# A change to a kernel

A Trainium2 kernel in raw Bass. Each change is traced through the code before it is run; then its result is given, and at the end why.

## The inputs

From the reference program:

~~~python
kernel_name = 'mk_decoder_preln_d1_seqx_r8_9c7a1d'
~~~

The reference program's inputs, by name, type and shape:

~~~text
x: float32 [4, 512, 128]
ctx_768: float32 [4, 32, 96]
L0_attn_W_q: float32 [128, 128]
L0_attn_W_dkv: float32 [128, 32]
L0_attn_W_uk: float32 [32, 128]
L0_attn_W_uv: float32 [32, 128]
L0_attn_W_o: float32 [128, 128]
L0_attn_ln_gamma: float32 [32]
L0_attn_ln_beta: float32 [32]
L0_xattn_Wq: float32 [128, 512]
L0_xattn_Wk: float32 [96, 512]
L0_xattn_Wv: float32 [96, 512]
L0_xattn_Wo: float32 [512, 128]
L0_xattn_bo: float32 [128]
L0_ffn_w_gate: float32 [352, 128]
L0_ffn_w_up: float32 [352, 128]
L0_ffn_w_down: float32 [128, 352]
~~~

## The kernel

This version passes the check below. Parts that the changes do not touch are left out, as marked.

~~~python
import concourse.bass as bass
from concourse import mybir
from contextlib import ExitStack
B, S, DM = 4, 512, 128
P = 128
NT = S // P
H, HD = 16, 8
LAT = 32
NG, GH = 4, 4
XH, XD, XK, CW = 8, 64, 32, 96
XI = XH * XD
FF = 352
BLK = 16
FFB = FF // BLK
WALL = 3 * P + 3 * P + FF
R = 4
RX = R + 1
G2 = 2
EPS = 1e-5
SCALE = float(HD) ** -0.5
XSCALE = float(XD) ** -0.5
ROUND = 1.5 * 2.0 ** 22
BIT_DOWN = 1.0 - 2.0 ** -24
NEG = -1.0e30
SPLIT = 6 * HD
Q_PARTS = [(0, 3), (0, 2), (0, 1)]
K_PARTS = [(0, 0, 0), (1, 1), (2,)]
OFF = [0, 512, 1024, 896]
MX_BANK, PV_BANK = 4, 7
NSLOT = B * NG
STAGGER = 2
LEAD = 6
LAST = (B - 1) * NT
SPACE = 2 * RX * P + R * (9 * P + 4 * XH * XK + 3 * FF + 3 * P)
MAX_STEPS = [((0, 3),), ((0, 4),), ((0, 5), (0, 6)), ((0, 7), (0, 8)), ((0, 9),), ((0, 10), (0, 11)), (), ((1, 0),),
             ((1, 1),), ((1, 2),)]
PAIR_STEPS = [((0, 2),), (), ((0, 3),), ((0, 4),), ((0, 5),), (), (), ((1, 0),), ((1, 1),), ()]
SCORE_STEPS = [0, 1, 3, 5, 6, 8]
MASK_STEPS = [4, 9]
HALF = 64
TWO_MINUS_ONES = -(1.0 + 0xBF80 * 2.0 ** -23)
MAX_PARTS, MAX_ROWS = 6, 7
WHEN = {"stats": (0, 0), "rstd": (0, 0), "xn": (0, 2), "xnT": (0, 3), "lat": (0, 4), "lat_stats": (0, 8),
# ... lines 44 to 47 left out
VALUES_IN = (1, 0)
def value_steps(n):
    if n < NSLOT - 2:
        return (5, 7, 8, 9, 9, 10, 11)
    return (2, 4, 5, 7, 8, 9, 9) if n < NSLOT - 1 else (0, 1, 2, 3, 3, 4, 4)
def value_work(n, u, steps):
    work = []
    for m in (n - 2, n - 1):
        if 0 <= m < NSLOT:
            work += [(m, i) for i in steps if 10 * (m + 1) + value_steps(m)[i] == 10 * n + u]
    return work
EARLY = 8
SET_UP = [(1, 1), (1, 4), (1, 8)]
MAX_UNITS = [(3, 0, 0, 1), (3, 1, 0, 1), (3, 0, 1, 1), (3, 1, 1, 1), (2, 0, 0, 1), (2, 1, 0, 1), (2, 0, 1, 1),
             (2, 1, 1, 1), (1, 0, 0, 2), (1, 1, 0, 2), (0, 0, 0, 2), (0, 1, 0, 2)]
def decoder_layer(nc, x, ctx_768, L0_attn_W_q, L0_attn_W_dkv, L0_attn_W_uk, L0_attn_W_uv, L0_attn_W_o,
# ... lines 64 to 66 left out
    ALU, ACT, AX = mybir.AluOpType, mybir.ActivationFunctionType, mybir.AxisListType
    parts_dram = nc.dram_tensor("parts_dram", (2, 6, H * HD, S), bf16).ap()
    ctx = ExitStack()
    with ctx:
        def sb(name, shape, dt=f32):
            return ctx.enter_context(nc.sbuf_tensor(name, shape, dt))
        def pb(name, cols=512, dt=f32):
            return ctx.enter_context(nc.psum_tensor(name, [P, cols], dt))
# ... lines 75 to 89 left out
        def early(shape):
            return carve("early", shape)
        def late(shape):
            return carve("late", shape)
        def sem(name):
            return ctx.enter_context(nc.semaphore(name))
# ... lines 96 to 101 left out
        wo = sb("wo", [P, DM])
# ... lines 103 to 125 left out
        ident = sb("ident", [P, P])
# ... lines 127 to 131 left out
        xin = sb("xin", [P, B, NT, DM])
# ... lines 133 to 158 left out
        attT = late([P, R, P])
        x1 = late([P, R, DM])
        x1b = late([P, RX, DM])
        stats2 = sb("stats2", [P, R, 6])
        mv2 = sb("mv2", [P, R, 2])
# ... lines 164 to 174 left out
        x2 = late([P, RX, DM])
        stats3 = sb("stats3", [P, R, 6])
        mv3 = sb("mv3", [P, R, 2])
# ... lines 178 to 192 left out
        outr = sb("outr", [P, NT, DM])
# ... lines 194 to 198 left out
        banks = misc + stp + mxp + [pvp]
        def bank_of(k, side):
            return side if k < LAST else 2 + k % NT
# ... lines 202 to 214 left out
        stored = [sem(f"stored{t}") for t in range(NT)]
        def wait(eng, name, value):
            if not isinstance(value, int):
                eng.wait_ge(s[name], value)
                eng.nop(nofuse=True)
            elif value > 0:
                eng.wait_ge(s[name], value)
        def blocks(ap):
            return ap.rearrange("p (a c) -> p a c", c=BLK)
        def spread(ap, n):
            return ap.unsqueeze(2).to_broadcast([P, ap.shape[1], n])
        def rope_sum(eng, ops, b, side):
            n = 2 * b + side
            wait(eng, "turned_d", n + 1)
            ops.tensor_tensor(roped[:, side, :], turned[:, side, 0, :], turned[:, side, 1, :], ALU.add)\
                .then_inc(s["roped_d"], 1)
        def part_rest(eng, ops, b, side):
            n = 2 * b + side
            wait(eng, "high_d", n + 1)
            ops.tensor_tensor(rest[:, side, :], roped[:, side, :], parts[:, side, 0, :], ALU.subtract)\
                .then_inc(s["rest_d"], 1)
        def part_low(eng, ops, b, side):
            n = 2 * b + side
            wait(eng, "mid_d", n + 1)
            ops.tensor_tensor(parts[:, side, 2, :], rest[:, side, :], parts[:, side, 1, :], ALU.subtract)\
                .then_inc(s["low_d"], 1)
        block = ctx.enter_context(nc.Block())
        def in_range(k):
            return 0 <= k < NSLOT
        def row_work(n, u):
            work = []
            for k in range(B * NT):
                first = 10 * (k + 5) if k < LAST else 10 * (LAST + 5) - LEAD + STAGGER * (k - LAST)
                at = 10 * n + u - first
                if 0 <= at < 40:
                    work.append(("abcd"[at // 10], k, at % 10))
            return sorted(work, key=lambda w: ("dcab".index(w[0]), w[1]))
        @block.sync
        def _(sp):
            def load_x(b):
                sp.dma_start(xin[:, b, :, :], x[b].rearrange("(t p) n -> p t n", p=P)).then_inc(x_loaded[b], 16)
            def store_parts(b, side):
# ... lines 257 to 260 left out
                for n, lot in enumerate((Q_PARTS, K_PARTS)[side]):
# ... lines 262 to 265 left out
                    else:
                        src = parts[:, side, n:n + 1, :].to_broadcast([P, width, S])
                    sp.dma_start(dst, src).then_inc(s["parts_stored" + str(side)], 16)
                    at += width
            def load_stacks(b, half):
                wait(sp, "st_mm", 6 * (NG * b - 2 + 2 * half))
                if b == 0:
                    wait(sp, "ones_ready", 2)
                for side, stack in ((0, qs), (1, ks)):
                    wait(sp, "parts_stored" + str(side), 48 * (b + 1))
                    src = parts_dram[side].rearrange("a (d h) n -> (a d) h n", h=H)
                    for r in range(2):
                        sp.dma_start(stack[HALF * r:HALF * r + SPLIT, 4 * half:4 * half + 4, :],
                                     src[:, 8 * half + r:8 * half + 8:2, :])\
                            .then_inc(s[("q_half", "k_half")[side] + str(half)], 16)
            def place_max(n):
                wait(sp, "nrows_d", n + 1)
                c = GH // 2 * (n % NG)
                for r in range(2):
                    sp.dma_start(qs[HALF * r + SPLIT:HALF * r + SPLIT + 2, c:c + GH // 2, :],
                                 nrows[GH * r:GH * r + GH, :]).then_inc(s["nrows_placed"], 16)
            def store(k):
                wait(sp, "outr_d", k + 1)
                b, t = k // NT, k % NT
                sp.dma_start(out0[b, t * P:(t + 1) * P, :], outr[:, t, :]).then_inc(stored[t], 16)
            load_x(0)
            sp.dma_start(wdkv[:, :], L0_attn_W_dkv).then_inc(s["attn_w_loaded"], 16)
# ... lines 293 to 296 left out
            for dst, src in ((context[:, :], ctx_768.rearrange("b k c -> (b k) c")), (xwq[:, :], L0_xattn_Wq),
                             (xwk[:, :], L0_xattn_Wk), (xwv[:, :], L0_xattn_Wv),
                             (xwo[:, :, :], L0_xattn_Wo.rearrange("(c p) n -> p c n", p=P)),
                             (bo[:, :], L0_xattn_bo.rearrange("(a n) -> a n", a=1).to_broadcast([P, DM]))):
                sp.dma_start(dst, src).then_inc(s["xattn_w_loaded"], 16)
            for at, src in ((0, L0_ffn_w_gate), (3 * P, L0_ffn_w_up)):
                sp.dma_start(wraw[:, at:at + 2 * P].rearrange("p (c k) -> p c k", c=2),
                             src[0:2 * P].rearrange("(c p) k -> p c k", p=P)).then_inc(s["ffn_w_loaded"], 16)
                sp.dma_start(wraw[0:FF - 2 * P, at + 2 * P:at + 3 * P], src[2 * P:FF]).then_inc(s["ffn_w_loaded"], 16)
            sp.dma_start(wraw[:, 6 * P:WALL], L0_ffn_w_down).then_inc(s["ffn_w_loaded"], 16)
            store_parts(0, 0)
# ... lines 308 to 325 left out
            for t in range(NT):
                sp.wait_ge(stored[t], 16 * B)
        @block.gpsimd
        def _(pool):
# ... lines 330 to 336 left out
            g.memset(causal[:, :], 0.0).then_inc(s["consts_ready"], 1)
            pool.wait_ge(s["consts_ready"], 1)
            for m in (ident, identb):
                g.affine_select(out=m[:, :], in_=m[:, :], compare_op=ALU.not_equal, fill=1.0, base=0,
# ... lines 341 to 343 left out
            g.memset(latT[:, :], 0.0).then_inc(s["consts_ready"], 1)
            def rstd_of(mv, var, rstd, name, sl, n):
                wait(pool, "mv" + name, n + 1)
                g.tensor_scalar(var[:, sl], mv[:, sl, 1], EPS, None, ALU.add).then_inc(s["var" + name], 1)
                wait(pool, "var" + name, n + 1)
                g.tensor_tensor(rstd[:, sl], var[:, sl], halfneg[:, sl], ALU.pow).then_inc(s["rstd" + name], 1)
            def mask_probs(n, pair):
                wait(pool, "probs_d", 6 * n + 3 * pair + 3)
                for j in range(NT):
                    m = probs[n % 2][:, 2 * pair:2 * pair + 2, OFF[j]:OFF[j] + P]
                    last = g.affine_select(out=m, in_=m, compare_op=ALU.is_ge, fill=0.0, base=0,
                                           pattern=[[0, 2], [1, P]], channel_multiplier=-1)
                last.then_inc(s["masked_d"], 1)
            def stage_a(k, u):
                r = k % R
                if u == 5:
                    rstd_of(mv2, var2, rstd2, "2_d", slice(r, r + 1), k)
                    wait(pool, "x1_d", k + 1)
                    wait(pool, "x2_d", k - RX + 1)
                    g.tensor_tensor(x1b[:, k % RX, :], x1[:, r, :], bo[:, :], ALU.add).then_inc(s["x1b_d"], 1)
            def stage_b(k, u):
                r = k % R
                if u == 4:
                    wait(pool, "xrden_d", k + 1)
                    wait(pool, "xprobT_mm", k - R + 1)
                    g.tensor_tensor(xprob[:, r, :].rearrange("p (h k) -> p h k", k=XK), xexp[:, r, :, :],
                                    spread(xrden[:, r, :], XK), ALU.mult).then_inc(s["xprob_d"], 1)
                if u == 7:
                    rstd_of(mv3, var3, rstd3, "3_d", slice(r, r + 1), k)
                if u == 9:
                    wait(pool, "recipx_d", k + 1)
                    wait(pool, "dqx_d", k - R + 1)
                    g.tensor_tensor(blocks(normx[:, r, :]), blocks(xn3[:, r, :]), spread(recipx[:, r, :], BLK),
                                    ALU.mult).then_inc(s["normx_d"], 1)
            def finish_fp4(norm, expo, scale, dst, sum_name, round_name, dq_name, n):
                wait(pool, sum_name, n + 1)
                g.tensor_tensor(norm, norm, expo, ALU.subtract).then_inc(s[round_name], 1)
                wait(pool, round_name, n + 1)
                g.tensor_tensor(blocks(dst), blocks(norm), spread(scale, BLK), ALU.mult).then_inc(s[dq_name], 1)
            def stage_c(k, u):
                r = k % R
                if u == 0:
                    wait(pool, "dqxT_mm", k - R + 1)
                    finish_fp4(normx[:, r, :], expx[:, r, :], scalex[:, r, :], dqx[:, r, :], "sumx_d", "roundx_d",
                               "dqx_d", k)
                if u == 7:
                    wait(pool, "reciph_d", k + 1)
                    g.tensor_tensor(blocks(tanh[:, r, :]), blocks(hid[:, r, :]), spread(reciph[:, r, :], BLK),
                                    ALU.mult).then_inc(s["normh_d"], 1)
                if u == 9:
                    finish_fp4(tanh[:, r, :], gated[:, r, :], scaleh[:, r, :], hid[:, r, :], "sumh_d", "roundh_d",
                               "dqh_d", k)
            def project(b, g_, u):
                if (g_, u) == WHEN["rstd"]:
                    rstd_of(mv1, var1, rstd1, "1_d", slice(0, NT), b)
                if (g_, u) == WHEN["lat_rstd"]:
                    rstd_of(mvl, varl, rstdl, "l_d", slice(0, NT), b)
                if (g_, u) == WHEN["sum0"]:
                    rope_sum(pool, g, b, 0)
                if (g_, u) == WHEN["rest0"]:
                    part_rest(pool, g, b, 0)
                if (g_, u) == WHEN["sum1"]:
                    rope_sum(pool, g, b, 1)
                if (g_, u) == WHEN["low0"]:
                    part_low(pool, g, b, 0)
                if (g_, u) == WHEN["rest1"]:
                    part_rest(pool, g, b, 1)
                if (g_, u) == WHEN["low1"]:
                    part_low(pool, g, b, 1)
            def weights():
                pool.wait_ge(s["w_recip"], 1)
                g.tensor_tensor(blocks(wnorm[:, :]), blocks(wraw[:, :]), spread(wrecip[:, :], BLK), ALU.mult)\
                    .then_inc(s["w_norm"], 1)
                finish_fp4(wnorm[:, :], wexp[:, :], wscale[:, :], wraw[:, :], "w_sum", "w_round", "w_dq", 0)
            project(0, *WHEN["rstd"])
            project(0, *WHEN["lat_rstd"])
            pool.wait_ge(s["latn_d"], 1)
            g.memset(kx[:, :, :, :], 0.0)
            g.memset(vx[:, :, :, :], 0.0).then_inc(s["cross_ready"], 1)
# ... lines 423 to 435 left out
        def _(act):
            def copy(dst, src, scale=1.0):
                return nc.scalar.activation(dst, src, ACT.Copy, scale=scale)
            for dst, src in ((gamma[:, :], L0_attn_ln_gamma.rearrange("(p a) -> p a", a=1)),
                             (beta[:, :], L0_attn_ln_beta.rearrange("(p a) -> p a", a=1)),
                             (cos[:, :], rope_cos), (sin[:, :], rope_sin), (wo[:, :], L0_attn_W_o)):
                act.dma_start(dst, src).then_inc(s["attn_w_loaded"], 16)
            def high_part(b, side):
                n = 2 * b + side
                wait(act, "roped_d", n + 1)
                wait(act, "parts_stored" + str(side), 48 * b)
                copy(parts[:, side, 0, :], roped[:, side, :]).then_inc(s["high_d"], 1)
            def mid_part(b, side):
                n = 2 * b + side
                wait(act, "rest_d", n + 1)
                copy(parts[:, side, 1, :], rest[:, side, :]).then_inc(s["mid_d"], 1)
            def project(b, g, u):
                if (g, u) == WHEN["xnT"]:
                    act.wait_ge(s["xnT_mm"], b + 1)
                    copy(xnT[:, :], misc[0][:, :]).then_inc(s["xnT_d"], 1)
                if (g, u) == WHEN["lat"]:
                    act.wait_ge(s["lat_mm"], b + 1)
                    wait(act, "latn_d", b)
                    copy(lat[:, :, :], misc[0][:, 0:NT * LAT].rearrange("p (t l) -> p t l", l=LAT))\
                        .then_inc(s["lat_d"], 1)
                if (g, u) == WHEN["latT"]:
                    act.wait_ge(s["latT_mm"], b + 1)
                    wait(act, "v_mm", b)
                    nc.scalar.activation(latT[0:LAT, :], misc[0][0:LAT, :], ACT.Identity, bias=beta[:, :],
                                         scale=gamma[:, :]).then_inc(s["latT_d"], 1)
                for side in range(2):
                    if (g, u) == WHEN[f"swap{side}"]:
                        act.wait_ge(s["cos_d"], 2 * b + side + 1)
                        wait(act, "low_d", 2 * b + side - 1)
                        copy(turned[0:P // 2, side, 1, :], banks[MX_BANK][P // 2:P, :])
                        copy(turned[P // 2:P, side, 1, :], banks[MX_BANK][0:P // 2, :]).then_inc(s["swapped_d"], 1)
                if (g, u) == WHEN["high0"]:
                    high_part(b, 0)
                if (g, u) == WHEN["mid0"]:
                    mid_part(b, 0)
                if (g, u) == WHEN["high1"]:
                    high_part(b, 1)
                if (g, u) == WHEN["mid1"]:
                    mid_part(b, 1)
            def values_in(b):
                act.wait_ge(s["v_mm"], b + 1)
                wait(act, "pv_mm", NG * b)
                copy(va[:, :, :, 0:HD], misc[0][:, :].rearrange("p (t h d) -> p t h d", t=NT, d=HD))\
                    .then_inc(s["va_d"], 1)
            def set_up(step):
                m = misc[(step + 1) % 2]
                act.wait_ge(s["set_mm"], step + 1)
                if step == 0:
                    copy(contextT[:, :], m[0:CW, 0:P]).then_inc(s["set_evac"], 1)
                elif step in (1, 2):
                    src = m[:, :].rearrange("p (c k) -> p c k", c=XI // P)
                    dst = (kx, vx)[step - 1]
                    copy(dst[0:XD, 0, :, :], src[0:XD])
                    copy(dst[XD:P, 1, :, :], src[XD:P]).then_inc(s["set_evac"], 1)
                elif step == 3:
                    copy(xwqT[:, :, :], m[:, :].rearrange("p (c k) -> p c k", c=XI // P)).then_inc(s["set_evac"], 1)
                elif step in (4, 5):
                    for i in range(4):
# ... lines 499 to 501 left out
                elif step in (6, 7):
                    copy(vwo[:, step - 6, :, :], m[:, :].rearrange("p (b n) -> p b n", b=B)).then_inc(s["set_evac"], 1)
                elif step in (8, 9):
                    copy(wguT[:, step - 8, :], m[:, 0:FF]).then_inc(s["set_evac"], 1)
                else:
                    copy(wdT[:, 0:2, :], m[:, 0:2 * P].rearrange("p (c n) -> p c n", c=2))
                    copy(wdT[0:FF - 2 * P, 2, :], m[0:FF - 2 * P, 2 * P:3 * P]).then_inc(s["set_evac"], 1)
            def exp_unit(n, u):
                act.wait_ge(s["st_mm"], 6 * n + u + 1)
                if u == 0:
                    wait(act, "pv_mm", n - 1)
                pair, k = u // 3, u % 3
                w = (512, 512, 256)[k]
                nc.scalar.activation(probs[n % 2][:, 2 * pair:2 * pair + 2, 512 * k:512 * k + w],
                                     st2[:, :].rearrange("p (h q) -> p h q", h=2)[:, :, 0:w], ACT.Exp, scale=SCALE)\
                    .then_inc(s["probs_d"], 1)
            def max_rows(n):
                act.wait_ge(s["nrows_mm"], n + 1)
                wait(act, "nrows_placed", 32 * n)
                copy(nrows[:, :], banks[MX_BANK + 2][0:2 * GH, 0:S // 2].bitcast(bf16)).then_inc(s["nrows_d"], 1)
            def values_out(n):
                act.wait_ge(s["pv_mm"], n + 1)
                wait(act, "oTT_mm", n - 1)
                copy(oT[:, n % G2, :], pvp[:, :]).then_inc(s["oT_d"], 1)
            def stage_a(k, u):
                r = k % R
                if u == 2:
                    act.wait_ge(s["attT_mm"], k + 1)
                    wait(act, "o_mm", k - R + 1)
                    copy(attT[:, r, :], banks[bank_of(k, 0)][:, 0:P]).then_inc(s["attT_d"], 1)
                if u == 9:
                    act.wait_ge(s["xn2T_mm"], k + 1)
                    wait(act, "sim_mm", k - R + 1)
                    copy(xn2T[:, r, :], banks[bank_of(k, 0)][:, 0:P]).then_inc(s["xn2T_d"], 1)
            def stage_b(k, u):
                r = k % R
                if u == 2:
                    act.wait_ge(s["xsh_d"], k + 1)
                    wait(act, "xprob_d", k - R + 1)
                    nc.scalar.activation(xexp[:, r, :, :], xsh[:, r, :, :], ACT.Exp).then_inc(s["xexp_d"], 1)
                if u == 5:
                    act.wait_ge(s["xprobT_mm"], k + 1)
                    wait(act, "xo_mm", k - R + 1)
                    copy(xprobT[:, r, :], banks[bank_of(k, 0)][:, 0:2 * P]).then_inc(s["xprobT_d"], 1)
            def stage_c(k, u):
                r = k % R
                if u == 3:
                    act.wait_ge(s["dqxT_mm"], k + 1)
                    wait(act, "up_mm", k - R + 1)
                    copy(dqxT[:, r, :], banks[bank_of(k, 1)][:, 0:P]).then_inc(s["dqxT_d"], 1)
                if u == 4:
                    act.wait_ge(s["gate_mm"], k + 1)
                    wait(act, "dqh_d", k - R + 1)
                    nc.scalar.activation(tanh[:, r, :], banks[bank_of(k, 1)][:, 0:FF], ACT.Tanh, scale=0.5)\
                        .then_inc(s["tanh_d"], 1)
            def stage_d(k, u):
                r = k % R
                if u == 1:
                    act.wait_ge(s["dqhT_mm"], k + 1)
                    wait(act, "down_mm", k - R + 1)
                    copy(dqhT[:, r, 0:2 * P], banks[bank_of(k, 1)][:, 0:2 * P])
                    copy(dqhT[0:FF - 2 * P, r, 2 * P:3 * P], banks[bank_of(k, 1)][0:FF - 2 * P, 2 * P:3 * P])\
                        .then_inc(s["dqhT_d"], 1)
            act.wait_ge(s["consts_ready"], 1)
            nc.scalar.activation(warm[:, :], halfneg[:, :], ACT.Exp)
            copy(ks[HALF + 32:P, :, :].rearrange("p c n -> p (c n)"),
                 halfneg[HALF + 32:P, 0:1].to_broadcast([32, H // 2 * S]), 2.0).then_inc(s["ones_ready"], 1)
            act.wait_ge(s["attn_w_loaded"], 16 * 9)
            act.wait_ge(s["consts_ready"], 2)
            for name in ("xnT", "lat", "swap0", "latT", "high0", "swap1", "mid0"):
# ... lines 572 to 600 left out
        def _(dve):
            v = nc.vector
            def row_stats(src, stats, mv, name, tiles, n, places=None):
                for t, at in zip(tiles, places or tiles):
                    last = v.bn_stats(stats[:, t, :], src[:, at, :])
                last.then_inc(s["stats" + name], 1)
                wait(dve, "stats" + name, n + 1)
                for t in tiles:
                    last = v.bn_aggr(mv[:, t, :], stats[:, t, :])
                last.then_inc(s["mv" + name], 1)
            def norm_rows(src, dst, mv, rstd, name, tiles, n, done, places=None):
                wait(dve, "rstd" + name, n + 1)
                for t, at in zip(tiles, places or tiles):
                    last = v.tensor_scalar(dst[:, t, :], src[:, at, :], mv[:, t, 0:1], rstd[:, t:t + 1],
                                           ALU.subtract, ALU.mult)
                last.then_inc(s[done], 1)
            def block_scale(src, scale, recip, max_name, scale_name, recip_name, n):
                v.tensor_reduce(scale, blocks(src), axis=AX.X, op=ALU.max, apply_absolute_value=True)\
                    .then_inc(s[max_name], 1)
                wait(dve, max_name, n + 1)
                v.tensor_scalar(scale, scale, 1.0 / 6.0, 1e-12, ALU.mult, ALU.max).then_inc(s[scale_name], 1)
                wait(dve, scale_name, n + 1)
                v.reciprocal(recip, scale).then_inc(s[recip_name], 1)
            def round_fp4(norm, expo, norm_name, exp_name, clamp_name, sum_name, n):
                wait(dve, norm_name, n + 1)
                v.tensor_scalar(expo.bitcast(i32), norm.bitcast(i32), 0x7F800000, None, ALU.bitwise_and)\
                    .then_inc(s[exp_name], 1)
                wait(dve, exp_name, n + 1)
                v.tensor_scalar(expo, expo, 1.0, ROUND, ALU.max, ALU.mult).then_inc(s[clamp_name], 1)
                wait(dve, clamp_name, n + 1)
                v.scalar_tensor_tensor(norm, norm, BIT_DOWN, expo, ALU.mult, ALU.add).then_inc(s[sum_name], 1)
            def turn_cos(b, side):
                n = 2 * b + side
                dve.wait_ge(s["rope_mm"], n + 1)
                wait(dve, "low_d", n - 1)
                v.tensor_tensor(turned[:, side, 0, :], banks[MX_BANK][:, :], cos[:, :], ALU.mult)\
                    .then_inc(s["cos_d"], 1)
            def turn_sin(b, side):
                n = 2 * b + side
                dve.wait_ge(s["swapped_d"], n + 1)
                v.tensor_tensor(turned[:, side, 1, :], turned[:, side, 1, :], sin[:, :], ALU.mult)\
                    .then_inc(s["turned_d"], 1)
            def project(b, g, u):
                if (g, u) == WHEN["stats"]:
                    dve.wait_ge(x_loaded[b], 16)
                    row_stats(xin[:, b], stats1, mv1, "1_d", range(NT), b)
                if (g, u) == WHEN["xn"]:
                    wait(dve, "xnT_mm", b)
                    norm_rows(xin[:, b], xn, mv1, rstd1, "1_d", range(NT), b, "xn_d")
                if (g, u) == WHEN["lat_stats"]:
                    dve.wait_ge(s["lat_d"], b + 1)
                    row_stats(lat, statsl, mvl, "l_d", range(NT), b)
                if (g, u) == WHEN["latn"]:
                    wait(dve, "latT_mm", b)
                    norm_rows(lat, latn, mvl, rstdl, "l_d", range(NT), b, "latn_d")
                for side in range(2):
                    if (g, u) == WHEN[f"cos{side}"]:
                        turn_cos(b, side)
                    if (g, u) == WHEN[f"sin{side}"]:
                        turn_sin(b, side)
            def sorted_weights():
                for dst, src in ((wq, wq_in), (wuk, wuk_in)):
                    last = v.tensor_copy(dst[:, :].rearrange("p (d h) -> p d h", d=HD),
                                         src[:, :].rearrange("p (h d) -> p d h", d=HD))
                last.then_inc(s["w_sorted"], 1)
            def weights():
                dve.wait_ge(s["ffn_w_loaded"], 16 * 5)
                block_scale(wraw[:, :], wscale[:, :], wrecip[:, :], "w_max", "w_scale", "w_recip", 0)
                round_fp4(wnorm[:, :], wexp[:, :], "w_norm", "w_exp", "w_clamp", "w_sum", 0)
            def max_unit(n, m):
                dve.wait_ge(s["mx_mm"], 12 * n + m + 1)
                if m == 0:
                    wait(dve, "nlow_d", n)
                i, r, c, k = MAX_UNITS[m]
                w = P * (i + 1)
                wait(dve, "rmax_d", 12 * n + m - 1)
                for e in range(k):
                    last = v.tensor_tensor_reduce(out=summed[:, m % 2, e * w:(e + 1) * w],
                                                  in0=mxp[m % 3][:, e * w:(e + 1) * w], in1=causal[:, S - w:S],
                                                  scale=1.0, scalar=NEG, op0=ALU.add, op1=ALU.max,
                                                  accum_out=rmax[:, i, r, c + e:c + e + 1])
                last.then_inc(s["rmax_d"], 1)
            def max_parts(n):
                dve.wait_ge(s["rmax_d"], 12 * (n + 1))
                wait(dve, "nrows_mm", n)
                v.tensor_copy(nparts[:, :, :, 0, :], rmax[:, :, :, :]).then_inc(s["nhigh_d"], 1)
                dve.wait_ge(s["nhigh_d"], n + 1)
                v.tensor_tensor(nparts[:, :, :, 1, :], rmax[:, :, :, :], nparts[:, :, :, 0, :], ALU.subtract)\
                    .then_inc(s["nlow_d"], 1)
            def normalise(n):
                b, g = n // NG, n % NG
                dve.wait_ge(s["oTT_mm"], n + 1)
                o = pvp[:, :].rearrange("p (t h c) -> p t h c", t=NT, c=32)
                v.reciprocal(rsum[:, n % G2, :].rearrange("p (t h) -> p t h", t=NT), o[:, :, :, HD])\
                    .then_inc(s["rsum_d"], 1)
                dve.wait_ge(s["rsum_d"], n + 1)
                wait(dve, "attT_mm", NT * (b - 1))
                total = rsum[:, n % G2, :].rearrange("p (t h) -> p t h", t=NT).unsqueeze(3)
                v.tensor_tensor(att[:, b % G2, :, GH * g:GH * g + GH, :], o[:, :, :, 0:HD],
                                total.to_broadcast([P, NT, GH, HD]), ALU.mult).then_inc(s["att_d"], 1)
            def stage_a(k, u):
                r = k % R
                if u == 4:
                    dve.wait_ge(s["o_mm"], k + 1)
                    wait(dve, "x1b_d", k - R + 1)
                    v.tensor_tensor(x1[:, r, :], banks[bank_of(k, 0)][:, 0:DM], xin[:, k // NT, k % NT, :], ALU.add)\
                        .then_inc(s["x1_d"], 1)
                    dve.wait_ge(s["x1_d"], k + 1)
                    row_stats(x1, stats2, mv2, "2_d", [r], k)
                if u == 7:
                    wait(dve, "xn2T_mm", k - R + 1)
                    norm_rows(x1, xn2, mv2, rstd2, "2_d", [r], k, "xn2_d")
            def stage_b(k, u):
                r = k % R
                if u == 1:
                    dve.wait_ge(s["sim_mm"], k + 1)
                    sim = banks[bank_of(k, 0)][:, 0:XH * XK].rearrange("p (h k) -> p h k", k=XK)
                    v.tensor_reduce(xmax[:, r, :], sim, axis=AX.X, op=ALU.max).then_inc(s["xmax_d"], 1)
                    dve.wait_ge(s["xmax_d"], k + 1)
                    wait(dve, "xexp_d", k - R + 1)
                    v.tensor_tensor(xsh[:, r, :, :], sim, spread(xmax[:, r, :], XK), ALU.subtract)\
                        .then_inc(s["xsh_d"], 1)
                if u == 3:
                    dve.wait_ge(s["xexp_d"], k + 1)
                    v.tensor_reduce(xden[:, r, :], xexp[:, r, :, :], axis=AX.X, op=ALU.add).then_inc(s["xden_d"], 1)
                    dve.wait_ge(s["xden_d"], k + 1)
                    wait(dve, "xprob_d", k - R + 1)
                    v.reciprocal(xrden[:, r, :], xden[:, r, :]).then_inc(s["xrden_d"], 1)
                if u == 7:
                    dve.wait_ge(s["xo_mm"], k + 1)
                    dve.wait_ge(s["x1b_d"], k + 1)
                    wait(dve, "outr_d", k - RX + 1)
                    v.tensor_tensor(x2[:, k % RX, :], banks[bank_of(k, 0)][:, 0:DM], x1b[:, k % RX, :], ALU.add).then_inc(s["x2_d"], 1)
                    dve.wait_ge(s["x2_d"], k + 1)
                    row_stats(x2, stats3, mv3, "3_d", [r], k, [k % RX])
                if u == 9:
                    wait(dve, "normx_d", k - R + 1)
                    norm_rows(x2, xn3, mv3, rstd3, "3_d", [r], k, "xn3_d", [k % RX])
                    wait(dve, "xn3_d", k + 1)
                    wait(dve, "dqx_d", k - R + 1)
                    block_scale(xn3[:, r, :], scalex[:, r, :], recipx[:, r, :], "maxx_d", "scalex_d", "recipx_d", k)
            def stage_c(k, u):
                r = k % R
                if u == 0:
                    wait(dve, "roundx_d", k - R + 1)
                    round_fp4(normx[:, r, :], expx[:, r, :], "normx_d", "expx_d", "clampx_d", "sumx_d", k)
                if u == 5:
                    dve.wait_ge(s["tanh_d"], k + 1)
                    wait(dve, "roundh_d", k - R + 1)
                    v.scalar_tensor_tensor(gated[:, r, :], tanh[:, r, :], 1.0, banks[bank_of(k, 1)][:, 0:FF], ALU.add, ALU.mult)\
                        .then_inc(s["gated_d"], 1)
                if u == 6:
                    dve.wait_ge(s["up_mm"], k + 1)
                    wait(dve, "dqhT_mm", k - R + 1)
                    v.scalar_tensor_tensor(hid[:, r, :], gated[:, r, :], 0.5, banks[bank_of(k, 1)][:, 0:FF], ALU.mult, ALU.mult)\
                        .then_inc(s["hid_d"], 1)
                    dve.wait_ge(s["hid_d"], k + 1)
                    wait(dve, "dqh_d", k - R + 1)
                    block_scale(hid[:, r, :], scaleh[:, r, :], reciph[:, r, :], "maxh_d", "scaleh_d", "reciph_d", k)
                if u == 8:
                    round_fp4(tanh[:, r, :], gated[:, r, :], "normh_d", "exph_d", "clamph_d", "sumh_d", k)
            def stage_d(k, u):
                if u == 2:
                    dve.wait_ge(s["down_mm"], k + 1)
                    if k >= NT:
                        dve.wait_ge(stored[k % NT], 16 * (k // NT))
                    v.tensor_tensor(outr[:, k % NT, :], banks[bank_of(k, 1)][:, 0:DM], x2[:, k % RX, :], ALU.add)\
                        .then_inc(s["outr_d"], 1)
            v.memset(ks[32:HALF, :, :].rearrange("p c n -> p (c n)").bitcast(f32), TWO_MINUS_ONES)                .then_inc(s["ones_ready"], 1)
            project(0, *WHEN["stats"])
            project(0, *WHEN["xn"])
            v.memset(va[:, :, :, :], 0.0).then_inc(s["va_ready"], 1)
            dve.wait_ge(s["va_ready"], 1)
            v.memset(va[:, :, :, HD:HD + 1], 1.0).then_inc(s["va_ready"], 1)
# ... lines 775 to 786 left out
            weights()
            for m in range(12):
                max_unit(0, m)
            max_parts(0)
            for m in range(3):
                max_unit(1, m)
            stages = {"a": stage_a, "b": stage_b, "c": stage_c, "d": stage_d}
            for n in range(NSLOT + 5):
                b, g = n // NG, n % NG
                for u in range(10):
                    if u == MAX_PARTS and in_range(n + 1):
                        max_parts(n + 1)
                    for m, _ in value_work(n, u, (6,)):
                        normalise(m)
                    for stage, k, step in row_work(n, u):
                        stages[stage](k, step)
                    if b < B - 1:
                        project(b + 1, g, u)
                    for ahead, m in MAX_STEPS[u]:
                        if in_range(n + 1 + ahead):
                            max_unit(n + 1 + ahead, m)
        @block.tensor
        def _(pe):
            mm, tr = nc.tensor.matmul, nc.tensor.transpose
            reader = [None, None] + 2 * [("probs_d", 6 * NSLOT)] + 4 * [None]
            def claim(bank, name, count):
                if reader[bank]:
                    wait(pe, *reader[bank])
                reader[bank] = (name, count)
                return banks[bank]
            def project(b, g, u):
                if (g, u) == WHEN["xnT"]:
                    pe.wait_ge(s["xn_d"], b + 1)
                    m = claim(0, "xnT_d", b + 1)
                    for t in range(NT):
                        last = tr(m[:, t * P:(t + 1) * P], xn[:, t, :], ident[:, :])
                    last.then_inc(s["xnT_mm"], 1)
                if (g, u) == WHEN["lat"]:
                    pe.wait_ge(s["xnT_d"], b + 1)
                    m = claim(0, "lat_d", b + 1)
                    for t in range(NT):
                        last = mm(m[:, t * LAT:(t + 1) * LAT], xnT[:, t * P:(t + 1) * P], wdkv[:, :],
                                  start=True, stop=True)
                    last.then_inc(s["lat_mm"], 1)
                if (g, u) == WHEN["latT"]:
                    pe.wait_ge(s["latn_d"], b + 1)
                    m = claim(0, "latT_d", b + 1)
                    for t in range(NT):
                        last = tr(m[0:LAT, t * P:(t + 1) * P], latn[:, t, :], ident[:, :])
                    last.then_inc(s["latT_mm"], 1)
                for side in range(2):
                    if (g, u) == WHEN[f"cos{side}"]:
                        m = claim(MX_BANK, "swapped_d", 2 * b + side + 1)
                        if side == 1:
                            pe.wait_ge(s["latT_d"], b + 1)
                        mm(m[:, :], (wq, wuk)[side][:, :], (xnT, latT)[side][:, :], start=True, stop=True)\
                            .then_inc(s["rope_mm"], 1)
            def values_in(b):
                pe.wait_ge(s["latT_d"], b + 1)
                m = claim(0, "va_d", b + 1)
                for t in range(NT):
                    last = mm(m[:, t * P:(t + 1) * P], latT[:, t * P:(t + 1) * P], wuv[:, :], start=True, stop=True)
                last.then_inc(s["v_mm"], 1)
# ... lines 850 to 903 left out
            def max_rows(n):
                pe.wait_ge(s["nlow_d"], n + 1)
                m = claim(MX_BANK + 2, "nrows_d", n + 1)[0:2 * GH, 0:S // 2].bitcast(bf16)
                for t in range(NT):
                    last = tr(m[:, t * P:(t + 1) * P], nparts[:, t, :, :, :].rearrange("p r a h -> p (r a h)"),
                              identb[:, :])
                last.then_inc(s["nrows_mm"], 1)
            def score_unit(n, u):
                if u == 0:
                    pe.wait_ge(s["nrows_placed"], 32 * (n + 1))
                wait(pe, "probs_d", 6 * n + u)
                pair, k = u // 3, u % 3
                c = GH // 2 * (n % NG) + pair
                for j, at in (((0, 0),), ((1, 0), (3, 384)), ((2, 0),))[k]:
                    for r in range(2):
                        rows = slice(HALF * r, HALF * r + SPLIT + 2)
                        last = mm(stp[r][:, at:at + S - P * j], ks[rows, c, j * P:(j + 1) * P], qs[rows, c, j * P:S],
                                  start=True, stop=True)
                last.then_inc(s["st_mm"], 1)
            def values(n, j):
                if j == 0:
                    pe.wait_ge(s["masked_d"], 2 * (n + 1))
                    pe.wait_ge(s["va_d"], n // NG + 1)
                    claim(PV_BANK, "oT_d", n + 1)
                for i in range(GH):
                    last = mm(pvp[32 * i:32 * i + 32, j * P:S], va[:, j, GH * (n % NG) + i, :],
                              probs[n % 2][:, i, OFF[j]:OFF[j] + S - P * j], start=(j == 0), stop=(j == NT - 1),
                              tile_position=(0, 32 * i))
                if j == NT - 1:
                    last.then_inc(s["pv_mm"], 1)
            def values_turned(n):
                pe.wait_ge(s["oT_d"], n + 1)
                m = claim(PV_BANK, "att_d", n + 1)
                for t in range(NT):
                    last = tr(m[:, t * P:(t + 1) * P], oT[:, n % G2, t * P:(t + 1) * P], ident[:, :])
                last.then_inc(s["oTT_mm"], 1)
            def stage_a(k, u):
                r, b, t = k % R, k // NT, k % NT
                if u == 2:
                    pe.wait_ge(s["att_d"], NG * (b + 1))
                    m = claim(bank_of(k, 0), "attT_d", k + 1)
                    tr(m[:, 0:P], att[:, b % G2, t, :, :].rearrange("p h d -> p (h d)"), ident[:, :])\
                        .then_inc(s["attT_mm"], 1)
                if u == 4:
                    pe.wait_ge(s["attT_d"], k + 1)
                    m = claim(bank_of(k, 0), "x1_d", k + 1)
                    mm(m[:, 0:DM], attT[:, r, :], wo[:, :], start=True, stop=True).then_inc(s["o_mm"], 1)
                if u == 9:
                    pe.wait_ge(s["xn2_d"], k + 1)
                    m = claim(bank_of(k, 0), "xn2T_d", k + 1)
                    tr(m[:, 0:P], xn2[:, r, :], ident[:, :]).then_inc(s["xn2T_mm"], 1)
            def stage_b(k, u):
                r, b = k % R, k // NT
                if u == 1:
                    pe.wait_ge(s["xn2T_d"], k + 1)
                    m = claim(bank_of(k, 0), "xsh_d", k + 1)
                    mm(m[:, 0:XH * XK], xn2T[:, r, :], wqk[:, b, :, :].rearrange("p h k -> p (h k)"),
                       start=True, stop=True).then_inc(s["sim_mm"], 1)
                if u == 5:
                    pe.wait_ge(s["xprob_d"], k + 1)
                    m = claim(bank_of(k, 0), "xprobT_d", k + 1)
                    for c in range(2):
                        last = tr(m[:, c * P:(c + 1) * P], xprob[:, r, c * P:(c + 1) * P], ident[:, :])
                    last.then_inc(s["xprobT_mm"], 1)
                if u == 7:
                    pe.wait_ge(s["xprobT_d"], k + 1)
                    m = claim(bank_of(k, 0), "x2_d", k + 1)
                    for c in range(2):
                        last = mm(m[:, 0:DM], xprobT[:, r, c * P:(c + 1) * P], vwo[:, c, b, :],
                                  start=(c == 0), stop=(c == 1))
                    last.then_inc(s["xo_mm"], 1)
            def stage_c(k, u):
                r = k % R
                if u == 3:
                    pe.wait_ge(s["dqx_d"], k + 1)
                    m = claim(bank_of(k, 1), "dqxT_d", k + 1)
                    tr(m[:, 0:P], dqx[:, r, :], ident[:, :]).then_inc(s["dqxT_mm"], 1)
                if u == 4:
                    pe.wait_ge(s["dqxT_d"], k + 1)
                    m = claim(bank_of(k, 1), "gated_d", k + 1)
                    mm(m[:, 0:FF], dqxT[:, r, :], wguT[:, 0, :], start=True, stop=True).then_inc(s["gate_mm"], 1)
                if u == 6:
                    m = claim(bank_of(k, 1), "hid_d", k + 1)
                    mm(m[:, 0:FF], dqxT[:, r, :], wguT[:, 1, :], start=True, stop=True).then_inc(s["up_mm"], 1)
            def stage_d(k, u):
                if u == 1:
                    pe.wait_ge(s["dqh_d"], k + 1)
                    m = claim(bank_of(k, 1), "dqhT_d", k + 1)
                    for c in range(3):
                        w = min(P, FF - c * P)
                        last = tr(m[0:w, c * P:(c + 1) * P], hid[:, k % R, c * P:c * P + w], ident[:, :])
                    last.then_inc(s["dqhT_mm"], 1)
                if u == 2:
                    pe.wait_ge(s["dqhT_d"], k + 1)
                    m = claim(bank_of(k, 1), "outr_d", k + 1)
                    for c in range(3):
                        w = min(P, FF - c * P)
                        last = mm(m[:, 0:DM], dqhT[0:w, k % R, c * P:(c + 1) * P], wdT[0:w, c, :],
                                  start=(c == 0), stop=(c == 2))
                    last.then_inc(s["down_mm"], 1)
            pe.wait_ge(s["consts_ready"], 2)
            project(0, *WHEN["xnT"])
            pe.wait_ge(s["attn_w_loaded"], 16 * 9)
            project(0, *WHEN["lat"])
            pe.wait_ge(s["w_sorted"], 1)
# ... lines 1009 to 1042 left out
_INS = ['x', 'ctx_768', 'L0_attn_W_q', 'L0_attn_W_dkv', 'L0_attn_W_uk', 'L0_attn_W_uv', 'L0_attn_W_o',
        'L0_attn_ln_gamma', 'L0_attn_ln_beta', 'L0_xattn_Wq', 'L0_xattn_Wk', 'L0_xattn_Wv', 'L0_xattn_Wo',
        'L0_xattn_bo', 'L0_ffn_w_gate', 'L0_ffn_w_up', 'L0_ffn_w_down']
def rope_tables():
    import numpy as np
    half = HD // 2
    inv_freq = (np.float32(1.0) / np.power(np.float32(10000.0), np.arange(half, dtype=np.float32) / np.float32(half)))
    angles = np.arange(S, dtype=np.float32)[None, :] * inv_freq.astype(np.float32)[:, None]
    rows = np.arange(H * HD) // H % half
    sign = np.where(np.arange(H * HD) < H * half, -1, 1).astype(np.float32)[:, None]
    return np.cos(angles).astype(np.float32)[rows], sign * np.sin(angles).astype(np.float32)[rows]
def kernel(**inputs):
# ... lines 1055 to 1061 left out
    for name, a in [(n, inputs[n]) for n in _INS] + [("rope_cos", cos), ("rope_sin", sin)]:
        a = _np.ascontiguousarray(a)
        arrays[f"in_{name}"] = a
        args[name] = nc.dram_tensor(f"in_{name}", a.shape, _mybir.dt.from_np(a.dtype), kind="ExternalInput").ap()
    args["out0"] = nc.dram_tensor("out_0", (B, S, DM), _mybir.dt.float32, kind="ExternalOutput").ap()
# ... lines 1067 to 1070 left out
~~~

## The check

Each version is built for the chip and then run in the instruction-level simulator with its race detector on. The run must end, and the outputs must be finite and agree with the reference within bounds. A version can fail by a data race, a semaphore race, a deadlock, NaN or inf, wrong values, a read of memory that it has not written, or a refusal by the build. The simulator fills memory that was never written with NaN and refuses most reads of bytes that still belong to an earlier tile.

## Change 1, to the kernel above

~~~diff
--- before.py
+++ after.py
@@ -359,7 +359,7 @@
                 if u == 5:
                     rstd_of(mv2, var2, rstd2, "2_d", slice(r, r + 1), k)
                     wait(pool, "x1_d", k + 1)
-                    wait(pool, "x2_d", k - RX + 1)
+                    wait(pool, "xo_mm", k - RX + 1)
                     g.tensor_tensor(x1b[:, k % RX, :], x1[:, r, :], bo[:, :], ALU.add).then_inc(s["x1b_d"], 1)
             def stage_b(k, u):
                 r = k % R
@@ -529,6 +529,11 @@
                     act.wait_ge(s["attT_mm"], k + 1)
                     wait(act, "o_mm", k - R + 1)
                     copy(attT[:, r, :], banks[bank_of(k, 0)][:, 0:P]).then_inc(s["attT_d"], 1)
+                if u == 4:
+                    act.wait_ge(s["stats2_d"], k + 1)
+                    wait(act, "x1b_d", k - R + 1)
+                    wait(act, "xn2_d", k - R + 1)
+                    copy(x1[:, r, :], banks[bank_of(k, 0)][:, 0:DM]).then_inc(s["x1_d"], 1)
                 if u == 9:
                     act.wait_ge(s["xn2T_mm"], k + 1)
                     wait(act, "sim_mm", k - R + 1)
@@ -543,6 +548,11 @@
                     act.wait_ge(s["xprobT_mm"], k + 1)
                     wait(act, "xo_mm", k - R + 1)
                     copy(xprobT[:, r, :], banks[bank_of(k, 0)][:, 0:2 * P]).then_inc(s["xprobT_d"], 1)
+                if u == 7:
+                    act.wait_ge(s["stats3_d"], k + 1)
+                    wait(act, "xn3_d", k - RX + 1)
+                    wait(act, "down_mm", k - RX + 1)
+                    copy(x2[:, k % RX, :], banks[bank_of(k, 0)][:, 0:DM]).then_inc(s["x2_d"], 1)
             def stage_c(k, u):
                 r = k % R
                 if u == 3:
@@ -562,6 +572,11 @@
                     copy(dqhT[:, r, 0:2 * P], banks[bank_of(k, 1)][:, 0:2 * P])
                     copy(dqhT[0:FF - 2 * P, r, 2 * P:3 * P], banks[bank_of(k, 1)][0:FF - 2 * P, 2 * P:3 * P])\
                         .then_inc(s["dqhT_d"], 1)
+                if u == 2:
+                    act.wait_ge(s["down_mm"], k + 1)
+                    if k >= NT:
+                        act.wait_ge(stored[k % NT], 16 * (k // NT))
+                    copy(outr[:, k % NT, :], banks[bank_of(k, 1)][:, 0:DM]).then_inc(s["outr_d"], 1)
             act.wait_ge(s["consts_ready"], 1)
             nc.scalar.activation(warm[:, :], halfneg[:, :], ACT.Exp)
             copy(ks[HALF + 32:P, :, :].rearrange("p c n -> p (c n)"),
@@ -608,6 +623,10 @@
                 for t in tiles:
                     last = v.bn_aggr(mv[:, t, :], stats[:, t, :])
                 last.then_inc(s["mv" + name], 1)
+            def psum_stats(src, stats, mv, name, r, n):
+                v.bn_stats(stats[:, r, :], src).then_inc(s["stats" + name], 1)
+                wait(dve, "stats" + name, n + 1)
+                v.bn_aggr(mv[:, r, :], stats[:, r, :]).then_inc(s["mv" + name], 1)
             def norm_rows(src, dst, mv, rstd, name, tiles, n, done, places=None):
                 wait(dve, "rstd" + name, n + 1)
                 for t, at in zip(tiles, places or tiles):
@@ -702,12 +721,9 @@
                 r = k % R
                 if u == 4:
                     dve.wait_ge(s["o_mm"], k + 1)
-                    wait(dve, "x1b_d", k - R + 1)
-                    v.tensor_tensor(x1[:, r, :], banks[bank_of(k, 0)][:, 0:DM], xin[:, k // NT, k % NT, :], ALU.add)\
-                        .then_inc(s["x1_d"], 1)
-                    dve.wait_ge(s["x1_d"], k + 1)
-                    row_stats(x1, stats2, mv2, "2_d", [r], k)
+                    psum_stats(banks[bank_of(k, 0)][:, 0:DM], stats2, mv2, "2_d", r, k)
                 if u == 7:
+                    wait(dve, "x1_d", k + 1)
                     wait(dve, "xn2T_mm", k - R + 1)
                     norm_rows(x1, xn2, mv2, rstd2, "2_d", [r], k, "xn2_d")
             def stage_b(k, u):
@@ -728,12 +744,9 @@
                     v.reciprocal(xrden[:, r, :], xden[:, r, :]).then_inc(s["xrden_d"], 1)
                 if u == 7:
                     dve.wait_ge(s["xo_mm"], k + 1)
-                    dve.wait_ge(s["x1b_d"], k + 1)
-                    wait(dve, "outr_d", k - RX + 1)
-                    v.tensor_tensor(x2[:, k % RX, :], banks[bank_of(k, 0)][:, 0:DM], x1b[:, k % RX, :], ALU.add).then_inc(s["x2_d"], 1)
-                    dve.wait_ge(s["x2_d"], k + 1)
-                    row_stats(x2, stats3, mv3, "3_d", [r], k, [k % RX])
+                    psum_stats(banks[bank_of(k, 0)][:, 0:DM], stats3, mv3, "3_d", r, k)
                 if u == 9:
+                    wait(dve, "x2_d", k + 1)
                     wait(dve, "normx_d", k - R + 1)
                     norm_rows(x2, xn3, mv3, rstd3, "3_d", [r], k, "xn3_d", [k % RX])
                     wait(dve, "xn3_d", k + 1)
@@ -759,13 +772,6 @@
                     block_scale(hid[:, r, :], scaleh[:, r, :], reciph[:, r, :], "maxh_d", "scaleh_d", "reciph_d", k)
                 if u == 8:
                     round_fp4(tanh[:, r, :], gated[:, r, :], "normh_d", "exph_d", "clamph_d", "sumh_d", k)
-            def stage_d(k, u):
-                if u == 2:
-                    dve.wait_ge(s["down_mm"], k + 1)
-                    if k >= NT:
-                        dve.wait_ge(stored[k % NT], 16 * (k // NT))
-                    v.tensor_tensor(outr[:, k % NT, :], banks[bank_of(k, 1)][:, 0:DM], x2[:, k % RX, :], ALU.add)\
-                        .then_inc(s["outr_d"], 1)
             v.memset(ks[32:HALF, :, :].rearrange("p c n -> p (c n)").bitcast(f32), TWO_MINUS_ONES)                .then_inc(s["ones_ready"], 1)
             project(0, *WHEN["stats"])
             project(0, *WHEN["xn"])
@@ -790,7 +796,7 @@
             max_parts(0)
             for m in range(3):
                 max_unit(1, m)
-            stages = {"a": stage_a, "b": stage_b, "c": stage_c, "d": stage_d}
+            stages = {"a": stage_a, "b": stage_b, "c": stage_c}
             for n in range(NSLOT + 5):
                 b, g = n // NG, n % NG
                 for u in range(10):
@@ -799,7 +805,8 @@
                     for m, _ in value_work(n, u, (6,)):
                         normalise(m)
                     for stage, k, step in row_work(n, u):
-                        stages[stage](k, step)
+                        if stage in stages:
+                            stages[stage](k, step)
                     if b < B - 1:
                         project(b + 1, g, u)
                     for ahead, m in MAX_STEPS[u]:
@@ -947,7 +954,8 @@
                 if u == 4:
                     pe.wait_ge(s["attT_d"], k + 1)
                     m = claim(bank_of(k, 0), "x1_d", k + 1)
-                    mm(m[:, 0:DM], attT[:, r, :], wo[:, :], start=True, stop=True).then_inc(s["o_mm"], 1)
+                    mm(m[:, 0:DM], ident[:, :], xin[:, b, t, :], start=True, stop=False)
+                    mm(m[:, 0:DM], attT[:, r, :], wo[:, :], start=False, stop=True).then_inc(s["o_mm"], 1)
                 if u == 9:
                     pe.wait_ge(s["xn2_d"], k + 1)
                     m = claim(bank_of(k, 0), "xn2T_d", k + 1)
@@ -967,10 +975,12 @@
                     last.then_inc(s["xprobT_mm"], 1)
                 if u == 7:
                     pe.wait_ge(s["xprobT_d"], k + 1)
+                    pe.wait_ge(s["x1b_d"], k + 1)
                     m = claim(bank_of(k, 0), "x2_d", k + 1)
+                    mm(m[:, 0:DM], ident[:, :], x1b[:, k % RX, :], start=True, stop=False)
                     for c in range(2):
                         last = mm(m[:, 0:DM], xprobT[:, r, c * P:(c + 1) * P], vwo[:, c, b, :],
-                                  start=(c == 0), stop=(c == 1))
+                                  start=False, stop=(c == 1))
                     last.then_inc(s["xo_mm"], 1)
             def stage_c(k, u):
                 r = k % R
@@ -996,10 +1006,11 @@
                 if u == 2:
                     pe.wait_ge(s["dqhT_d"], k + 1)
                     m = claim(bank_of(k, 1), "outr_d", k + 1)
+                    mm(m[:, 0:DM], ident[:, :], x2[:, k % RX, :], start=True, stop=False)
                     for c in range(3):
                         w = min(P, FF - c * P)
                         last = mm(m[:, 0:DM], dqhT[0:w, k % R, c * P:(c + 1) * P], wdT[0:w, c, :],
-                                  start=(c == 0), stop=(c == 2))
+                                  start=False, stop=(c == 2))
                     last.then_inc(s["down_mm"], 1)
             pe.wait_ge(s["consts_ready"], 2)
             project(0, *WHEN["xnT"])
~~~

### Trace

1. Hunks in order.
 - Pool `stage_a` u 5: the wait before writing `x1b[:, k % RX]` becomes `xo_mm` instead of `x2_d`.
 - ACT `stage_a` u 4: a new copy from the bank to `x1[:, r]`, incrementing `x1_d`.
 - ACT `stage_b` u 7: a new copy from the bank to `x2[:, k % RX]`, incrementing `x2_d`.
 - ACT `stage_d` u 2: a new copy to `outr`, incrementing `outr_d`.
 - DVE: `psum_stats` reads PSUM; the adds into `x1`, `x2` and `outr` go, and so does `stage_d`. `x1_d` and `x2_d` are waited for before `norm_rows`.
 - DVE loop: filters stage "d".
 - PE: three identity matmuls put `xin`, `x1b` and `x2` into the accumulation groups, and a wait on `x1b_d` is added.

2. Arithmetic. `mm(m[:, 0:DM], ident[:, :], xin[:, b, t, :], start=True, stop=False)` yields `ident.T @ xin = xin`, shape [128,128]. The next matmul has `start=False` and adds `attT.T @ wo` over the same 128 columns and 128 partitions. The first clears the bits of the bank and sets them over its columns, so the second accumulates; the Trainium skill's PSUM page states this rule. For `xo_mm` the order is ident, c=0, c=1, with stop on c=1. For `down_mm` it is ident and then c=0,1,2. With c=2, w=96 rows contract, but the output still has 128 partitions. No other group enters the bank between these matmuls, since they are consecutive on PE. The sums equal the old ones up to fp32 order.

3. Operands. `ident` is `sb("ident", [P, P])`, and `sb` defaults to f32. `xin` is the same, and `x1b` and `x2` come from `late` with no dtype named. The body of `carve` is left out. PE reads SBUF and writes PSUM, ACT reads PSUM and writes SBUF, and DVE `bn_stats` reads one PSUM input of 128 columns. All are legal.

4. Does PE see its new inputs written? `xin[:, b]`: DVE waits `x_loaded[b]` before producing `xn_d`, and PE waits `xn_d` at b+1 in `project`, long before stage a of that b; nothing rewrites `xin`. `x1b`: the added `pe.wait_ge(s["x1b_d"], k + 1)` closes it. `x2` in stage d: `x2_d` is waited by DVE before `xn3`, then follow `maxx_d`, the pool's `dqx_d`, and on to `dqh_d`, which PE waits at u 1. Closed by that chain. `ident` was complete at `consts_ready` 2.

5. Is the PSUM bank safe between DVE and ACT? For k=0, bank 0: PE `o_mm`=1, DVE waits it and runs `bn_stats`, incrementing `stats2_d`=1. ACT waits `stats2_d` at 1, then copies and increments `x1_d`=1. The next claimer of bank 0 waits `x1_d`, which covers both reads. The same holds for `stats3_d`/`x2_d`. In stage d only ACT reads, and `outr_d` guards the claim. So no two engines meet in the bank.

6. Reuse of `x1[:, r]`, k=4, r=0. The readers of k=0 are the pool add (`x1b_d`) and DVE `norm_rows` (`xn2_d`). ACT waits `x1b_d` at 1 and `xn2_d` at 1. Both are covered. For the last, k=15, the values are 12.

7. Reuse of `x1b[:, k % RX]`, k=5. The reader is now the PE identity matmul of k=0. `xo_mm` is on the later matmul of the same group; matmuls complete in program order by the TensorE page of the Trainium skill, so `xo_mm` at 1 covers it.

8. Reuse of `x2[:, k % RX]`, k=5. The readers are DVE `norm_rows` (`xn3_d` at 1) and the PE identity matmul (`down_mm` at 1). ACT waits for both. DVE no longer reads `x2` in statistics or for `outr`.

9. Statistics buffers. `psum_stats` writes `stats2[:, r]` with no self-wait beforehand. The earlier reader is `bn_aggr` of k-4. It incremented `mv2_d`, the pool waited for that before `rstd2_d`, and DVE waited `rstd2_d` at k-3 in `norm_rows`. In the tail k=15 has stats at step 174, and k=11 ran `norm_rows` at 167. For stats3, k=15 is at 187 and k=11's norm at 179. `bn_aggr` itself still waits for its own `bn_stats`. `mv` readers: pool by the same chain, and `norm_rows` earlier on DVE, before `stats2_d` can reach k+1.

10. Does the removed DVE code take waits needed elsewhere? `x1b_d` k-R+1 protected `x1`, now on ACT. `outr_d` k-RX+1 protected `x2`, now `down_mm`. The self-waits on `x1_d` and `x2_d` protected the statistics read of SBUF, which is gone. `xn2`, `xn3`, `hid` and `gated` keep their own waits. `late` may alias early buffers. ACT's writes come after `stats2_d` or `stats3_d`, so they inherit everything DVE had passed when it formerly wrote.

11. `outr`: ACT waits `stored[k % NT]` at 16·(k//NT), so for k=4, 16 on `stored[0]`. The next store of that slot needs the coming `outr_d`, so no other increment can meet the wait. SP waits `outr_d` at k+1, the increments are in k order, and the last is at step 170+32=202, inside 210.

12. Can the new ACT→DVE→PE waits close a cycle? Steady step u 7: PE needs `xprobT_d` (ACT u 5) and `x1b_d` (pool, 12 steps earlier); DVE needs `xo_mm`; ACT needs `stats3_d`. `down_mm` for k-5 lies at first(k)-18, before first(k)+17. Tail: k=15 copies `x2` at 187, and `down_mm` of k=10 is at 182. `x1b` of k=15 at 175 needs `xo_mm` of k=10 at 167. In one step the row items come in the same sorted order on each engine, so the item chains do not cross.

13. Attention work in the same step: DVE runs `normalise` before rows. `value_steps(15)` puts index 6 at 164, where ACT has a new copy for k=11 (u 4). If values_out is index 4, it is at 163, before it. `max_parts` at u 6 precedes u 7 and needs only earlier units and `nrows_mm` of the slot before.

14. Is there a bank 0 meeting with `project`? "lat" is at (0,4), the same u as the `x1` copy: n=8, k=3. PE claims bank 0 for both. If ACT ran `project` before rows while PE ran rows first, PE's claim would wait for `x1_d` behind `lat_d`'s copy. DVE's printed loop does rows and then `project`; the ACT and PE loops lie in omitted lines 572 to 600 and 1009 to 1042. With DVE's order on all engines the `x1` copy comes first and `lat_mm` follows it. The printed lines show no cycle; the point stays open but is no finding.

15. Weighing. Each moved write has its readers' waits, the group flags are right, and every new operand is legal and written first. The riskiest new access is ACT's read of the bank next to DVE's `bn_stats`, closed by `act.wait_ge(s["stats2_d"], k + 1)`. The remaining risk is the order in the unseen ACT loop. The version is expected to pass.

Verdict before the run: it passes the check (chance of passing: 77 in 100).

### Result

The version passed the check. It also gave the right result on a Trainium2 chip.

## Why change 1 passed

A near version failed with a data race:

~~~text
PsumBankConflict: PSUM bank conflict (core 0): Activation READ(misc0) and the earlier DVE READ(misc0) both use PSUM bank 6, partitions 0-31, and nothing orders them: the earlier instruction is DVE instruction #332 and engine Activation is only synchronized with DVE instructions through #325.
Prior Instruction I-2343 : DVE BNStats wait:S[o_mm]>=1 out=[dt.float32@stats2_set:[[24, 128], [1, 6]]] in=[dt.float32@misc0_set:[[512, 128], [1, 128]]]  update:S[stats2_d]++1
Current Instruction I-1155 : ACT Activation wait:S[o_mm]>=1 out=[dt.float32@space_set+512:[[15744, 128], [1, 128]]] in=[dt.float32@misc0_set:[[512, 128], [1, 128]], 0, 1, 0] func=ActivationFunctionType.Copy  update:S[x1_d]++1
~~~

From that version to this one (the hunks that bear on the fault; 3 others are left out):

~~~diff
--- before.py
+++ after.py
@@ -531,5 +531,5 @@
                     copy(attT[:, r, :], banks[bank_of(k, 0)][:, 0:P]).then_inc(s["attT_d"], 1)
                 if u == 4:
-                    act.wait_ge(s["o_mm"], k + 1)
+                    act.wait_ge(s["stats2_d"], k + 1)
                     wait(act, "x1b_d", k - R + 1)
                     wait(act, "xn2_d", k - R + 1)
@@ -550,5 +550,5 @@
                     copy(xprobT[:, r, :], banks[bank_of(k, 0)][:, 0:2 * P]).then_inc(s["xprobT_d"], 1)
                 if u == 7:
-                    act.wait_ge(s["xo_mm"], k + 1)
+                    act.wait_ge(s["stats3_d"], k + 1)
                     wait(act, "xn3_d", k - RX + 1)
                     wait(act, "down_mm", k - RX + 1)
~~~

The easiest place to break is the PSUM read that this change splits between two engines. After `o_mm`, DVE `bn_stats` and the ACT copy into `x1` both read `banks[bank_of(k, 0)][:, 0:DM]`; after `xo_mm` the same holds for `x2`.

The deciding rule comes from the Trainium skill's PSUM page and the checker agrees: two engines may not access one bank and quadrant at once, even when both only read. `act.wait_ge(s["stats2_d"], k + 1)` keeps it, because `stats2_d` is incremented by `bn_stats` itself, so the ACT read starts after the DVE read has completed. `act.wait_ge(s["stats3_d"], k + 1)` does the same for `x2`.

The near version waited for `o_mm` at both readers. Its message names that pair: DVE BNStats with `wait:S[o_mm]>=1` and the ACT Activation with `wait:S[o_mm]>=1`, both on `misc0`. ACT was ordered only through DVE instruction #325, while the read is #332. The `xo_mm` pair has the same shape, but no message names it.

The new order also lets one claim suffice: `x1_d` follows `stats2_d`, so PE's next claim of the bank on `x1_d` covers both readers. In stage d only ACT reads the `down_mm` result. The page reports `PSUM_COLLISION` and mostly wrong data for such a read pair on trn2; the near version on a chip is not run.

The trace in hindsight. The forecast was right. Step 5 decided it: `bn_stats` increments `stats2_d`, ACT waits for that, and the next claim on `x1_d` covers both reads. Steps 6 to 8 close the slot reuse of `x1`, `x1b` and `x2`, and the recounted numbers hold: 174 against 167, 187 against 179, 187 against 182, 175 against 167. Step 3 left the dtype of `x1b` and `x2` to the omitted `carve`, and steps 13 and 14 leaned on ACT and PE loops that are left out. The pass settles the `project` order doubt of step 14 for the simulator, and the chip run gave the right result too.

To carry over. When a change makes a second engine read a matmul result that another engine also reads, check that one reader waits for the other's completion and not merely for the matmul, and that the next claim of the bank waits for the later reader.
